# Expert phase: moving the result stores to the ScalarE queue, sharing one list of loop segments between SP and ScalarE, and splitting each combine round into two per-choice halves

A Trainium2 kernel in raw Bass, reviewed for correctness before it was run.

## The reference

~~~python
import numpy as np
import jax
import jax.numpy as jnp
def _softmax(x, axis=-1):
    return jax.nn.softmax(x, axis=axis)
def _gelu(x):
    return jax.nn.gelu(x, approximate=True)
def _silu(x):
    return jax.nn.silu(x)
def _sigmoid(x):
    return jax.nn.sigmoid(x)
def _layernorm(x, axis=-1, eps=1e-05):
    m = jnp.mean(x, axis=axis, keepdims=True)
    v = jnp.var(x, axis=axis, keepdims=True)
    return (x - m) / jnp.sqrt(v + eps)
def _scatter_add(tgt, idx, src, axis=0):
    return tgt.at[idx].add(src)
def _segment_sum(src, seg, n):
    return jax.ops.segment_sum(src, seg, n)
kernel_name = 'mk_adj_ffn_d1_adj_r2_0b26ac'
def setup_inputs(seed: int=0):
    np.random.seed(seed)
    _w = jnp.asarray
    def _rec_inputs():
        import jax
        import jax.numpy as jnp
        _gk = jax.random.key(seed)
        x = -0.0002928 + 1 * jax.random.normal(jax.random.fold_in(_gk, 1), (8, 1024, 128), jnp.float32)
        _w = (1.0 + jnp.arange(1024, dtype=jnp.float32)) ** (-0.5)
        _w = _w / _w.mean()
        _pij = jnp.clip(0.0078125 * _w[:, None] * _w[None, :], 0.0, 1.0)
        _a = jax.random.uniform(jax.random.fold_in(_gk, 2), (8, 1024, 1024)) < _pij
        adj = _a.astype(jnp.int32)
        return (x, adj)
    x, adj = _rec_inputs()
    def _L0_gnn_setup():
        import jax, jax.numpy as jnp
        import numpy as np
        B, N, DIN, DOUT = (16, 512, 128, 128)
        NEG_SLOPE = 0.2
        key = jax.random.key(seed)
        k1, k2, k3, k4 = jax.random.split(key, 4)
        h = jax.random.normal(k1, (B, N, DIN), dtype=jnp.float32)
        adj_mask = jax.random.randint(k2, (B, N, N), 0, 2, dtype=jnp.int32)
        W = jax.random.normal(k3, (DOUT, DIN), dtype=jnp.float32) * (1.0 / np.sqrt(DIN))
        a = jax.random.normal(k4, (2 * DOUT,), dtype=jnp.float32) * (1.0 / np.sqrt(2 * DOUT))
        return {'h': h, 'adj_mask': adj_mask, 'W': W, 'a': a}
    _L0_gnn_all = _L0_gnn_setup()
    _L0_gnn_in = {k: v for k, v in _L0_gnn_all.items() if k in ('W', 'a')}
    del _L0_gnn_all
    def _L0_ffn_setup():
        import jax, jax.numpy as jnp
        import numpy as np
        B, S, D, F, E, K = (8, 1024, 128, 512, 8, 2)
        key = jax.random.key(seed)
        ks = jax.random.split(key, 10)
        s = 0.02
        return {'x': jax.random.normal(ks[0], (B, S, D), dtype=jnp.float32), 'Wr': jax.random.normal(ks[1], (D, E), dtype=jnp.float32) * s, 'W1s': jax.random.normal(ks[2], (D, F), dtype=jnp.float32) * s, 'b1s': jnp.zeros((F,), dtype=jnp.float32), 'W2s': jax.random.normal(ks[3], (F, D), dtype=jnp.float32) * s, 'b2s': jnp.zeros((D,), dtype=jnp.float32), 'W1p': jax.random.normal(ks[4], (E, D, F), dtype=jnp.float32) * s, 'b1p': jnp.zeros((E, F), dtype=jnp.float32), 'W2p': jax.random.normal(ks[5], (E, F, D), dtype=jnp.float32) * s, 'b2p': jnp.zeros((E, D), dtype=jnp.float32)}
    _L0_ffn_all = _L0_ffn_setup()
    _L0_ffn_in = {k: v for k, v in _L0_ffn_all.items() if k in ('Wr', 'W1s', 'b1s', 'W2s', 'b2s', 'W1p', 'b1p', 'W2p', 'b2p')}
    del _L0_ffn_all
    return {'x': x, 'adj': adj, 'L0_gnn_W': _L0_gnn_in['W'], 'L0_gnn_a': _L0_gnn_in['a'], 'L0_ffn_Wr': _L0_ffn_in['Wr'], 'L0_ffn_W1s': _L0_ffn_in['W1s'], 'L0_ffn_b1s': _L0_ffn_in['b1s'], 'L0_ffn_W2s': _L0_ffn_in['W2s'], 'L0_ffn_b2s': _L0_ffn_in['b2s'], 'L0_ffn_W1p': _L0_ffn_in['W1p'], 'L0_ffn_b1p': _L0_ffn_in['b1p'], 'L0_ffn_W2p': _L0_ffn_in['W2p'], 'L0_ffn_b2p': _L0_ffn_in['b2p']}
def reference(x, adj, L0_gnn_W, L0_gnn_a, L0_ffn_Wr, L0_ffn_W1s, L0_ffn_b1s, L0_ffn_W2s, L0_ffn_b2s, L0_ffn_W1p, L0_ffn_b1p, L0_ffn_W2p, L0_ffn_b2p):
    import jax
    import jax.numpy as jnp
    def _L0_gnn_ref(h, adj_mask, W, a):
        import jax, jax.numpy as jnp
        import numpy as np
        B, N, DIN, DOUT = (16, 512, 128, 128)
        NEG_SLOPE = 0.2
        Wh = jnp.einsum('bnd,od->bno', h, W)
        d = Wh.shape[-1]
        a1, a2 = (a[:d], a[d:])
        ei = Wh @ a1
        ej = Wh @ a2
        e = ei[:, :, None] + ej[:, None, :]
        e = jnp.where(e > 0, e, NEG_SLOPE * e)
        e = jnp.where(adj_mask == 0, -jnp.inf, e)
        alpha = jax.nn.softmax(e, axis=-1)
        alpha = jnp.where(jnp.isnan(alpha), 0.0, alpha)
        h_out = jnp.einsum('bij,bjo->bio', alpha, Wh)
        return h_out
    def _L0_ffn_ref(x, Wr, W1s, b1s, W2s, b2s, W1p, b1p, W2p, b2p):
        import jax, jax.numpy as jnp
        import numpy as np
        B, S, D, F, E, K = (8, 1024, 128, 512, 8, 2)
        gelu = lambda t: jax.nn.gelu(t, approximate=False)
        shared = gelu(x @ W1s + b1s) @ W2s + b2s
        rw = jax.nn.softmax(x @ Wr, axis=-1)
        topw, topi = jax.lax.top_k(rw, K)
        topw = topw / jnp.sum(topw, axis=-1, keepdims=True)
        mask = jnp.sum(jax.nn.one_hot(topi, E, dtype=topw.dtype) * topw[..., None], axis=-2)
        h = gelu(jnp.einsum('bsd,edf->bsef', x, W1p) + b1p)
        priv = jnp.einsum('bsef,efd->bsed', h, W2p) + b2p
        routed = jnp.einsum('bsed,bse->bsd', priv, mask)
        return shared + routed
    x = x + _L0_gnn_ref(_layernorm(x, axis=-1), adj, L0_gnn_W, L0_gnn_a)
    x = x + _L0_ffn_ref(_layernorm(x, axis=-1), L0_ffn_Wr, L0_ffn_W1s, L0_ffn_b1s, L0_ffn_W2s, L0_ffn_b2s, L0_ffn_W1p, L0_ffn_b1p, L0_ffn_W2p, L0_ffn_b2p)
    return x
_drawn_inputs = setup_inputs
def setup_inputs(seed=0):
    import zlib
    import numpy as np
    out = dict(_drawn_inputs(seed))
    spreads = {'L0_ffn_b1s': (0.0, 0.376),
     'L0_ffn_b2s': (0.0, 0.1),
     'L0_ffn_b1p': (0.0, 0.513),
     'L0_ffn_b2p': (0.0, 0.1)}
    factors = {}
    for name, (base, spread) in spreads.items():
        noise = np.random.default_rng([zlib.crc32(name.encode()), seed]).standard_normal(out[name].shape)
        drawn = base * np.exp(spread * noise) if base else spread * noise
        out[name] = jnp.asarray(drawn.astype(out[name].dtype))
    for name, factor in factors.items():
        out[name] = (out[name] * factor).astype(out[name].dtype)
    return out
~~~

## The kernel before

This version passed the check below.

Parts that the change does not touch are left out, as marked.

~~~python
from contextlib import ExitStack
import concourse.bass as bass
from concourse import mybir
F32 = mybir.dt.float32
F32R = mybir.dt.float32r
BF16 = mybir.dt.bfloat16
I32 = mybir.dt.int32
U32 = mybir.dt.uint32
ALU = mybir.AluOpType
ACT = mybir.ActivationFunctionType
AX = mybir.AxisListType.X
RMAX = bass.bass_isa.ReduceOp.max
P = 128
SLOPE = 0.2
EPS = 1e-5
TINY = 1e-30
HUGE = 3.0e38
def gnn_moe_layer(nc, x, adj, gnn_W, gnn_a, Wr, W1s, b1s, W2s, b2s, W1p, b1p, W2p, b2p, out):
    NB, N, D = x.shape
    F = W1s.shape[1]
    E = Wr.shape[1]
    NT = N // P
    NC = F // P
    H = 512
    NH = N // H
    T = 512
    TB = T // P
    TSH = T.bit_length() - 1
    GROUPS = [NB - 2, 2]
    assert D == P and N % H == 0 and sum(GROUPS) == NB and 2 * D + 2 * D <= H
    GT = [(2 * g * N - E) // T + E for g in GROUPS]
    REG = [g * N + T for g in GROUPS]
    GBASE = [0, E * REG[0] + T]
    SHARED = GBASE[1] + E * REG[1] + T
    ROWS = SHARED + NB * N
    ST = NB * N // T
    TILE0 = [0, GT[0] + ST]
    NTILES = GT[0] + ST + GT[1]
    COMB = T // P
    ROUNDS = NB * NT // COMB
    ROUNDS_A = GROUPS[0] * NT // COMB
    PAIRS = NTILES // 2 - 2
    COMB_PAIR = PAIRS - ROUNDS_A
    B_PAIR = (TILE0[1] - 4) // 2
    PART0 = [0, GT[0], TILE0[1], NTILES]
    assert NTILES % 2 == 0 and 2 * COMB_PAIR > GT[0] + 2
    GM = max(GT)
    ctx = ExitStack()
    with ctx:
        def sb(name, shape, dt):
            return ctx.enter_context(nc.sbuf_tensor(name, shape, dt))
        def sem(name):
            return ctx.enter_context(nc.semaphore(name))
        def sems(name, n=2):
            return [sem(f"{name}{i}") for i in range(n)]
        bank = [ctx.enter_context(nc.psum_tensor(f"bank{i}", [P, H], F32)) for i in range(8)]
        wsplit = nc.dram_tensor("wsplit", [E + 1, P, 2, 2 * F], F32, kind="Internal").ap()
        xrows = nc.dram_tensor("xrows", [ROWS, D], F32, kind="Internal").ap()
        yrows = [nc.dram_tensor(f"yrows{i}", [n * T, D], F32, kind="Internal").ap()
                 for i, n in enumerate((GT[0], ST, GT[1]))]
        ident = sb("ident", [P, P], F32)
        identb = sb("identb", [P, P], BF16)
# ... lines 63 to 81 left out
        NBR = (E + 1) * (NC + 1)
# ... lines 83 to 102 left out
        R = sb("R", [P, 2, N], F32)
        PT = sb("PT", [P, 2, N], F32)
# ... lines 105 to 156 left out
        yTs = over_masks(T)
        ys = over_masks(2, TB, D)
        g12 = over_masks(COMB, 2, D)
        gsh, oa, ob, ot = (over_masks(COMB, D) for _ in range(4))
        hh = sb("hh", [P, 2, NC, T], F32R)
        hl = sb("hl", [P, 2, NC, T], F32R)
# ... lines 163 to 170 left out
        yTp, xTp, yRp = (bank[4], bank[7]), bank[5], bank[6]
        s_zero, s_iota, s_const = sem("s_zero"), sem("s_iota"), sem("s_const")
        s_par, s_wt, s_wcopy, s_wirep = sem("s_par"), sem("s_wt"), sem("s_wcopy"), sem("s_wirep")
        s_brow, s_bT, s_btab = sem("s_brow"), sem("s_bT"), sem("s_btab")
        s_wraw, s_whi, s_wlo, s_wst = sems("s_wraw"), sem("s_whi"), sem("s_wlo"), sems("s_wst")
        s_x, s_adj, s_msk = sems("s_x"), sems("s_adj"), sem("s_msk")
        s_stat, s_lnsum, s_lnsq, s_var = sems("s_stat"), sems("s_lnsum"), sems("s_lnsq"), sems("s_var")
        s_vareps, s_rstd = sems("s_vareps"), sems("s_rstd")
        s_xn, s_xnt, s_xnT, s_Whp, s_Whc, s_ei = (sem(n) for n in ("s_xn", "s_xnt", "s_xnT", "s_Whp", "s_Whc", "s_ei"))
        s_mx, s_M, s_cM, s_BD, s_nB, s_E1, s_crow = (sem(n) for n in ("s_mx", "s_M", "s_cM", "s_BD", "s_nB", "s_E1", "s_crow"))
        s_mT, s_R, s_PT, s_at = sem("s_mT"), sem("s_R"), sem("s_PT"), sem("s_at")
        s_den, s_rden, s_res = sem("s_den"), sem("s_rden"), sem("s_res")
        s_xn2, s_xn2t, s_x2T, s_lg, s_route, s_mm = (sem(n) for n in ("s_xn2", "s_xn2t", "s_x2T", "s_lg", "s_route", "s_mm"))
        s_yslot = sem("s_yslot")
        s_oh, s_hit, s_gslot = sem("s_oh"), sem("s_hit"), sem("s_gslot")
        s_dm, s_ed, s_gate, s_rank, s_pos, s_slot = (sem(n) for n in ("s_dm", "s_ed", "s_gate", "s_rank", "s_pos", "s_slot"))
        s_carry, s_scat, s_shx = sem("s_carry"), sems("s_scat"), sems("s_shx")
        s_tstep, s_tab, s_tabS, s_tail = sem("s_tstep"), sem("s_tab"), sem("s_tabS"), sem("s_tail")
        s_xin, s_w1, s_w2 = sems("s_xin"), sems("s_w1"), sems("s_w2")
        s_xT, s_xh, s_xl, s_hp, s_hf, s_hh, s_hl = (sem(n) for n in ("s_xT", "s_xh", "s_xl", "s_hp", "s_hf", "s_hh", "s_hl"))
        s_yT, s_yTs, s_yR, s_ys, s_yst = sem("s_yT"), sem("s_yTs"), sem("s_yR"), sem("s_ys"), sems("s_yst")
        s_g, s_gsh, s_oa, s_ob, s_ot, s_out = sems("s_g", COMB), sem("s_gsh"), sem("s_oa"), sem("s_ob"), sem("s_ot"), sem("s_out")
        s_alone = sem("s_alone")
        block = ctx.enter_context(nc.Block())
        def stage1(eng, ahead, attend):
            def at(b):
                return b, b % 2, b // 2
            ahead(at(0))
            attend(at(0), None, at(1))
            attend(at(1), at(0), at(2))
            attend(at(2), at(1), at(3))
            with eng.Fori(1, NB // 2 - 1) as p:
                attend((2 * p + 1, 1, p), (2 * p, 0, p), (2 * p + 2, 0, p + 1))
                attend((2 * p + 2, 0, p + 1), (2 * p + 1, 1, p), (2 * p + 3, 1, p + 1))
            attend(at(NB - 1), at(NB - 2), None)
            attend(None, at(NB - 1), None)
        def stage2(step, loop):
            for k in range(4):
                step(k, k % 2)
            loop()
            for k in range(NTILES - 2, NTILES + 2):
                step(k, k % 2)
        def alone(eng):
            eng.sem_inc(s_alone, 1)
        def isint(v):
            return isinstance(v, int)
        @block.sync
        def _(sp):
            sp.dma_start(Wg[:, :], gnn_W).then_inc(s_par, 16)
            with nc.allow_non_contiguous_dma(reason="256 values once"):
                sp.dma_start(acol[:, :], gnn_a.rearrange("(k o) -> o k", k=2)).then_inc(s_par, 16)
            sp.dma_start(Wr_sb[:, :], Wr).then_inc(s_par, 16)
            def load_x(b, q, half):
                if not (isint(half) and half == 0):
                    sp.wait_ge(s_x[q], 16 * half)
                    alone(sp)
                sp.dma_start(res[:, bass.ds(b * NT, NT), :], x[b].rearrange("(t p) d -> p t d", p=P)).then_inc(s_x[q], 16)
            load_x(0, 0, 0)
            load_x(1, 1, 0)
# ... lines 230 to 233 left out
            sp.dma_start(brow[n1 + E:NBR, :], b2s.rearrange("(a p) -> a p", a=1)).then_inc(s_brow, 16)
            with sp.Fori(1, NB // 2) as h:
                load_x(2 * h, 0, h)
                load_x(2 * h + 1, 1, h)
            def raw_weights(e):
                if e >= 2:
                    sp.wait_ge(s_wlo, e - 1)
                src1, src2 = (W1p[e], W2p[e]) if e < E else (W1s, W2s)
                sp.dma_start(wraw[:, e % 2, 0, :], src1).then_inc(s_wraw[e % 2], 16)
                sp.dma_start(wraw[:, e % 2, 1, :].rearrange("p (c d) -> p c d", c=NC),
# ... lines 244 to 251 left out
            for g in range(2):
                r = GBASE[g] + E * REG[g]
                sp.dma_start(xrows[r:r + T, :].rearrange("(k p) d -> p k d", p=P), zrow[:, :, :]).then_inc(s_tail, 16)
            def store_x2(b, q, half):
                sp.wait_ge(s_xn2, b + 1)
                alone(sp)
                if not (isint(half) and half == 0):
                    sp.wait_ge(s_shx[q], 16 * half)
                    alone(sp)
                sp.dma_start(xrows[bass.ds(SHARED + b * N, N), :].rearrange("(t p) d -> p t d", p=P),
# ... lines 262 to 267 left out
            def tails(g):
                sp.wait_ge(s_tab, g + 1)
                for e in range(E):
                    r = sp.value_load(tab_tail[0:1, g, e:e + 1], min_val=0, max_val=ROWS - T)
                    sp.dma_start(xrows[bass.ds(r, T), :].rearrange("(k p) d -> p k d", p=P),
                                 zrow[:, :, :]).then_inc(s_tail, 16)
            def filled(g):
                for q in range(2):
                    sp.wait_ge(s_scat[q], 16 * 2 * NT * sum(GROUPS[:g + 1]) // 2)
                sp.wait_ge(s_tail, 16 * (2 + E * (g + 1)))
            def load_rows(k, r):
                if not (isint(k) and k < 2):
                    sp.wait_ge(s_xT, k - 1)
                    alone(sp)
                row = sp.value_load(tab_x[0:1, bass.ds(k, 1)], min_val=0, max_val=ROWS - T)
                sp.dma_start(xs[:, r, :, :], xrows[bass.ds(row, T), :].rearrange("(k p) d -> p k d", p=P)).then_inc(s_xin[r], 16)
            def load_w1(k, r):
                e = sp.value_load(tab_e[0:1, bass.ds(k, 1)], min_val=0, max_val=E)
                if not (isint(k) and k < 2):
                    sp.wait_ge(s_hp, NC * (k - 1))
                    alone(sp)
                sp.dma_start(w1[:, r, :].bitcast(F32), wsplit[e, :, 0, :]).then_inc(s_w1[r], 16)
                if not (isint(k) and k < 2):
                    sp.wait_ge(s_hf, NC * (k - 1))
                    alone(sp)
                sp.dma_start(b1[:, r, :], b1t[:, e, :]).then_inc(s_w1[r], 16)
            def load_w2(k, r):
                e = sp.value_load(tab_e[0:1, bass.ds(k, 1)], min_val=0, max_val=E)
                if not (isint(k) and k < 2):
                    sp.wait_ge(s_yT, k - 1)
                    alone(sp)
                sp.dma_start(w2[:, r, :].bitcast(F32), wsplit[e, :, 1, :]).then_inc(s_w2[r], 16)
                if not (isint(k) and k < 2):
                    sp.wait_ge(s_yTs, k - 1)
                    alone(sp)
                sp.dma_start(b2[:, r, :], b2t[:, bass.ds(e, 1)]).then_inc(s_w2[r], 16)
            def store_y(k, r, half, part):
                sp.wait_ge(s_ys, k + 1)
                alone(sp)
                if not (isint(half) and half == 0):
                    sp.wait_ge(s_yst[r], 16 * half)
                    alone(sp)
                sp.dma_start(yrows[part][bass.ds((k - PART0[part]) * T, T), :].rearrange("(k p) d -> p k d", p=P),
                             ys[:, r, :, :]).then_inc(s_yst[r], 16)
            def part_of(k):
                return sum(k >= p for p in PART0[1:3])
            def step(k, r):
                h = k // 2 if isint(k) else None
                if isint(k):
                    if k + 1 < NTILES:
                        load_w1(k + 1, 1 - r)
                    if k < NTILES:
                        load_w2(k, r)
                    if k + 2 < NTILES:
                        load_rows(k + 2, r)
                    if k >= 2:
                        store_y(k - 2, r, h - 1, part_of(k - 2))
            def shared_rows(c, stored):
                if not (isint(c) and c == 0):
                    sp.wait_ge(s_oa, c)
                    alone(sp)
                for r in range(2):
                    sp.wait_ge(s_yst[r], 16 * stored)
                    alone(sp)
                sp.dma_start(gsh[:, :, :], yrows[1][bass.ds(c * T, T), :].rearrange("(k p) d -> p k d", p=P)).then_inc(s_gsh, 16)
            def store_out(c):
                sp.wait_ge(s_ot, c + 1)
                alone(sp)
                sp.dma_start(out.rearrange("b n d -> (b n) d")[bass.ds(c * T, T), :].rearrange("(k p) d -> p k d", p=P),
                             ot[:, :, :]).then_inc(s_out, 16)
            tails(0)
            filled(0)
            sp.wait_ge(s_mT, NB * NT)
            sp.wait_ge(s_wst[0], 16 * (E // 2 + 1))
            sp.wait_ge(s_wst[1], 16 * (E // 2))
            sp.wait_ge(s_btab, 1)
            sp.wait_ge(s_tabS, 2)
            load_rows(0, 0)
            load_rows(1, 1)
            load_w1(0, 0)
            step(0, 0)
            step(1, 1)
            store_x2(NB - 2, 0, NB // 2 - 1)
            store_x2(NB - 1, 1, NB // 2 - 1)
            tails(1)
            def pair(m, comb, first):
                if comb:
                    shared_rows(m - COMB_PAIR, m)
                load_w1(2 * m + 3, 1)
                load_w2(2 * m + 2, 0)
                load_rows(2 * m + 4, 0)
                store_y(2 * m, 0, m, part_of(2 * first))
                load_w1(2 * m + 4, 0)
                load_w2(2 * m + 3, 1)
                load_rows(2 * m + 5, 1)
                store_y(2 * m + 1, 1, m, part_of(2 * first + 1))
                if comb and first > COMB_PAIR:
                    store_out(m - COMB_PAIR - 1)
            for q in range(2):
                sp.wait_ge(s_shx[q], 16 * (NB // 2))
            assert COMB_PAIR < B_PAIR < PAIRS
            edges = {0, 1, COMB_PAIR, COMB_PAIR + 1, B_PAIR, PAIRS}
            for p in PART0[1:3]:
                edges |= {p // 2, (p + 1) // 2}
            edges = sorted(edges)
            for lo, hi in zip(edges, edges[1:]):
                if lo == B_PAIR:
                    filled(1)
                if hi - lo == 1:
                    pair(lo, lo >= COMB_PAIR, lo)
                else:
                    with sp.Fori(lo, hi) as m:
                        pair(m, lo >= COMB_PAIR, lo)
            store_out(ROUNDS_A - 1)
            for k in range(NTILES - 2, NTILES + 2):
                step(k, k % 2)
            for c in range(ROUNDS_A, ROUNDS):
                shared_rows(c, NTILES // 2)
                store_out(c)
            sp.wait_ge(s_out, 16 * ROUNDS)
        @block.gpsimd
        def _(pool):
            pool.memset(ident[:, :], 0.0)
            pool.memset(identb[:, :], 0.0)
            pool.memset(before[:, :], 0.0)
            pool.memset(onesb[:, :], 1.0)
            pool.memset(onesf[:, :], 1.0)
            pool.memset(zero_e[:, :], 0.0)
            pool.memset(minus_half[:, :], -0.5)
            pool.memset(coefM[:, 0:1], -1.0)
            pool.memset(coefM[:, 1:2], -SLOPE)
            pool.memset(coefM[:, 2:3], SLOPE - 1.0)
# ... lines 400 to 415 left out
            pool.tensor_copy(iota_t[:, :, :], iota_ti[:, :, :]).then_inc(s_const, 1)
            s0, s1 = GT[0], GT[0] + ST
            pool.iota(tab_x[:, s0:s1], [[T, ST]], base=SHARED, channel_multiplier=0).then_inc(s_tabS, 1)
            pool.iota(tab_e[:, s0:s1], [[0, ST]], base=E, channel_multiplier=0).then_inc(s_tabS, 1)
            def load_adj(b, q, half):
                if not (isint(b) and b < 2):
                    pool.wait_ge(s_mT, NT * (b - 1))
                    pool.wait_ge(s_adj[q], 32 * half)
                for k in range(2):
                    pool.dma_start(adjm[:, q, k * NT // 2:(k + 1) * NT // 2, :],
# ... lines 426 to 433 left out
            def batch_max(b):
                pool.wait_ge(s_mx, b + 1)
                if not (isint(b) and b == 0):
                    pool.wait_ge(s_cM, b)
                alone(pool)
                pool.partition_all_reduce(Mb[:, :], mx[:, :], P, RMAX).then_inc(s_M, 1)
            def scatter(b, q):
                pool.wait_ge(s_slot, b + 1)
                pool.wait_ge(s_xn2, b + 1)
                alone(pool)
                for c in range(2):
                    for t in range(NT):
                        pool.indirect_dma_start(xrows, bass.IndirectOffsetOnAxis(ap=sslot[:, q, c, t:t + 1], axis=0),
                                                xn2[:, q, t, :], None).then_inc(s_scat[q], 16)
            def ahead(nxt):
                b, q, half = nxt
                rstd(0, b)
                batch_max(b)
            def attend(cur, fin, nxt):
                if nxt:
                    load_adj(*nxt)
                if fin:
                    rstd(1, fin[0])
                if nxt:
                    rstd(0, nxt[0])
                if nxt:
                    batch_max(nxt[0])
                if fin:
                    scatter(fin[0], fin[1])
            load_adj(0, 0, 0)
            stage1(pool, ahead, attend)
            def gather(c, part):
                for i in range(COMB):
                    if not (isint(c) and c == 0):
                        pool.wait_ge(s_ot, c)
                        pool.wait_ge(s_g[i], 32 * c)
                    alone(pool)
                    for ch in range(2):
                        pool.indirect_dma_start(g12[:, i, ch, :], None, yrows[part],
                                                bass.IndirectOffsetOnAxis(ap=gslot[:, ch, i:i + 1], axis=0)).then_inc(s_g[i], 16)
            def load_slots(c):
                if not (isint(c) and c == 0):
                    for i in range(COMB):
                        pool.wait_ge(s_g[i], 32 * c)
                pool.tensor_copy(gslot[:, :, :], slots[:, :, bass.ds(c * COMB, COMB)]).then_inc(s_gslot, 1)
                pool.wait_ge(s_gslot, c + 1)
            pool.wait_ge(s_yslot, 2)
            for r in range(2):
                pool.wait_ge(s_yst[r], 16 * ((GT[0] + 1 - r) // 2))
            load_slots(0)
            gather(0, 0)
            with pool.Fori(1, ROUNDS_A) as c:
                load_slots(c)
                gather(c, 0)
            for r in range(2):
                pool.wait_ge(s_yst[r], 16 * (NTILES // 2))
            with pool.Fori(ROUNDS_A, ROUNDS) as c:
                load_slots(c)
                gather(c, 2)
        @block.tensor
        def _(pe):
            pe.wait_ge(s_const, 1)
            pe.wait_ge(s_par, 48)
            pe.transpose(tp[0][:, 0:P], Wg[:, :], ident[:, :])
            pe.matmul(ws[:, 0:2], Wg[:, :], acol[:, :], start=True, stop=True).then_inc(s_wt, 1)
            pe.wait_ge(s_brow, 64)
            pe.transpose(tp[1][:, 0:NBR], brow[:, :], ident[0:NBR, 0:NBR]).then_inc(s_bT, 1)
            pe.wait_ge(s_wirep, 1)
            pe.wait_ge(s_btab, 1)
            def project(b, q):
# ... lines 504 to 513 left out
                for g in range(3):
# ... lines 515 to 522 left out
                    if g < 2:
                        pe.matmul(tp[g][:, :], wirep[:, :], xnT[:, g * H:(g + 1) * H], start=True, stop=True).then_inc(s_ei, 1)
            def mask_T(b, q, jt):
                n = NT * b + jt
# ... lines 527 to 553 left out
            def logits(b):
                pe.wait_ge(s_x2T, 2 * b + 2)
                pe.wait_ge(s_Whc, 3 * NB if isint(b) and b == NB - 1 else 3 * (b + 2))
                if not (isint(b) and b == 0):
                    pe.wait_ge(s_carry, b + 2 if isint(b) and b > GROUPS[0] else b + 1)
                for t in range(NT):
                    i = pe.matmul(lgp[:, t, :], x2T[:, t * P:(t + 1) * P], Wr_sb[:, :], start=True, stop=True)
# ... lines 561 to 592 left out
            def rows_T(k, r):
                pe.wait_ge(s_xin[r], 16 * (k // 2 + 1) if isint(k) else 16 * half_of[0])
                if not (isint(k) and k == 0):
                    pe.wait_ge(s_xl, k)
# ... lines 597 to 599 left out
            def up(k, r, c):
                if c == 0:
                    pe.wait_ge(s_w1[r], 32 * (k // 2 + 1) if isint(k) else 32 * half_of[1])
                    pe.wait_ge(s_xl, k + 1)
                if not (isint(k) and k == 0):
                    pe.wait_ge(s_hf, NC * (k - 1) + c + 1)
                f = slice(c * P, (c + 1) * P)
                split_product(hps[c][:, :], w1[:, r, f], w1[:, r, F:][:, f], xh[:, r, :], xl[:, r, :], True, True).then_inc(s_hp, 1)
            def down(k, r, c):
                pe.wait_ge(s_hl, NC * k + c + 1)
                if c == 0:
                    pe.wait_ge(s_w2[r], 32 * (k // 2 + 1) if isint(k) else 32 * half_of[2])
                    if not (isint(k) and k < 2):
                        pe.wait_ge(s_yTs, k - 1)
# ... lines 614 to 617 left out
            def rows_back(k):
                pe.wait_ge(s_yTs, k + 1)
                if not (isint(k) and k == 0):
                    pe.wait_ge(s_ys, k)
                for t in range(TB):
                    i = pe.transpose(yRp[:, t * P:(t + 1) * P], yTs[:, t * P:(t + 1) * P], ident[:, :])
                i.then_inc(s_yR, 1)
            half_of = [None, None, None]
            def step(k, r):
                static = isint(k)
                for c in range(NC):
# ... lines 629 to 634 left out
                    if not static or 1 <= k <= NTILES:
                        down(k - 1, 1 - r, c)
            def loop():
                with pe.Fori(1, PAIRS) as m:
                    half_of[:] = [m + 2, m + 2, m + 1]
# ... lines 640 to 647 left out
        def _(act):
# ... lines 649 to 725 left out
                    act.wait_ge(s_hp, NC * (k - 1))
                copy(xh[:, r, :], xTp[:, :]).then_inc(s_xh, 1)
            def gelu(k, r, c):
                act.wait_ge(s_hp, NC * k + c + 1)
                if not (isint(k) and NC * k + c < 2):
                    act.wait_ge(s_hl, NC * k + c - 1)
                act.activation(hf[:, c % 2, :], hps[c][:, :], ACT.Gelu, bias=b1[:, r, c:c + 1]).then_inc(s_hf, 1)
            def result(k, r):
                act.wait_ge(s_yT, k + 1)
                if not (isint(k) and k == 0):
                    act.wait_ge(s_yR, k)
                act.activation(yTs[:, :], yTp[r][:, :], ACT.Identity, bias=b2[:, r, :]).then_inc(s_yTs, 1)
            def rows_out(k, r, half):
                act.wait_ge(s_yR, k + 1)
                if not (isint(k) and k < 2):
                    act.wait_ge(s_yst[r], 16 * half)
                copy(ys[:, r, :, :], yRp[:, :].rearrange("p (t d) -> p t d", d=D)).then_inc(s_ys, 1)
            def step(k, r, half):
                static = isint(k)
                if not static or 2 <= k:
                    result(k - 2, r)
                for c in range(NC):
                    if not static or k < NTILES:
                        gelu(k, r, c)
                    if c == 1 and (not static or k + 1 < NTILES):
                        x_high(k + 1, 1 - r)
                    if c == 3 and (not static or k >= 2):
                        rows_out(k - 2, r, half - 1)
            def loop():
                with act.Fori(1, PAIRS) as m:
                    step(2 * m + 2, 0, m + 1)
                    step(2 * m + 3, 1, m + 1)
            x_high(0, 0)
            stage2(lambda k, r: step(k, r, k // 2), loop)
        @block.vector
        def _(dve):
            dve.wait_ge(s_const, 1)
            dve.wait_ge(s_zero, 1)
            dve.tensor_copy(carry[:, :], base[:, 0, :]).then_inc(s_carry, 1)
            def ln_stats(k, b, src):
                L = lnt[:, k]
                alone(dve)
                for t in range(NT):
                    i = dve.bn_stats(stat[:, k, t, :], src(t))
                i.then_inc(s_stat[k], 1)
                dve.wait_ge(s_stat[k], b + 1)
# ... lines 772 to 774 left out
                dve.wait_ge(s_lnsum[k], b + 1)
                dve.tensor_scalar(L[:, 5, :], L[:, 0, :], 0.5, None, ALU.mult)
                dve.tensor_tensor(L[:, 3, :], L[:, 1, :], L[:, 1, :], ALU.mult).then_inc(s_lnsq[k], 1)
                dve.wait_ge(s_lnsq[k], b + 1)
# ... lines 779 to 784 left out
            def rows(b):
                return lambda t: res[:, b * NT + t, :]
            def norm1_stats(b, q, half):
                dve.wait_ge(s_x[q], 16 * (half + 1))
                ln_stats(0, b, rows(b))
            def norm1(b):
                if not (isint(b) and b == 0):
                    dve.wait_ge(s_xnt, 2 * b)
                ln_apply(0, b, rows(b), lambda t: xn[:, t, :], s_xn)
            def mask(b, q, half):
                dve.wait_ge(s_adj[q], 32 * (half + 1))
                dve.tensor_scalar(adjm[:, q, :, :], adjm[:, q, :, :], 0.0, None, ALU.not_equal).then_inc(s_msk, 1)
            def factors(b, q):
                dve.wait_ge(s_Whc, 3 * b + 3)
# ... lines 799 to 802 left out
                if not (isint(b) and b == 0):
                    dve.wait_ge(s_E1, 2 * b)
                dve.tensor_scalar(cM[:, :], coefM[:, :], Mb[:, 0:1], None, ALU.mult).then_inc(s_cM, 1)
                dve.wait_ge(s_BD, b + 1)
                dve.tensor_scalar(nBc[:, q, :], Bc[:, q, :], -1.0, None, ALU.mult).then_inc(s_nB, 1)
                dve.wait_ge(s_E1, 2 * b + 2)
                dve.tensor_scalar(crow[:, q, :], crow[:, q, :], 1.0, None, ALU.min).then_inc(s_crow, 1)
            def soft(b, q, jt):
                n = NT * b + jt
# ... lines 812 to 832 left out
            def norm2_stats(b):
                dve.wait_ge(s_res, b + 1)
                ln_stats(1, b, rows(b))
            def norm2(b, q, half):
                if not (isint(half) and half == 0):
                    dve.wait_ge(s_scat[q], 16 * 2 * NT * half)
                    dve.wait_ge(s_shx[q], 16 * half)
                ln_apply(1, b, rows(b), lambda t: xn2[:, q, t, :], s_xn2)
            def over_e(v):
                return v.rearrange("p (t a) -> p t a", a=1).broadcast_to([P, NT, E])
            def route(b):
# ... lines 844 to 850 left out
                for c in range(2):
# ... lines 852 to 856 left out
                    if c == 0:
                        dve.tensor_tensor(oh[:, c, :, :], cand[:, :, :], over_e(first[:, :]), ALU.is_equal).then_inc(s_oh, 1)
                        dve.wait_ge(s_oh, 2 * b + 1)
                        link(dve.scalar_tensor_tensor(Ls[:, 1, :, :], oh[:, 0, :, :], -HUGE, Ls[:, 0, :, :], ALU.mult, ALU.add), 6)
                    else:
                        dve.tensor_tensor(oh[:, c, :, :], cand[:, :, :], over_e(first[:, :]), ALU.is_equal).then_inc(s_oh, 1)
                        dve.wait_ge(s_oh, 2 * b + 2)
                dve.tensor_tensor(mm[:, :, :], oh[:, 0, :, :], oh[:, 1, :, :], ALU.add).then_inc(s_mm, 1)
                dve.tensor_tensor(dm[:, :], m12[:, 1, :], m12[:, 0, :], ALU.subtract).then_inc(s_dm, 1)
            def queue(b, q):
                dve.wait_ge(s_ed, b + 1)
                dve.tensor_scalar(ed1[:, :], ed[:, :], 1.0, None, ALU.add).then_inc(s_gate, 1)
                dve.wait_ge(s_gate, 3 * b + 1)
                dve.reciprocal(gates[:, 0, bass.ds(b * NT, NT)], ed1[:, :]).then_inc(s_gate, 1)
                dve.wait_ge(s_gate, 3 * b + 2)
                dve.tensor_tensor(gates[:, 1, bass.ds(b * NT, NT)], ed[:, :], gates[:, 0, bass.ds(b * NT, NT)], ALU.mult).then_inc(s_gate, 1)
                dve.wait_ge(s_rank, b + 1)
                start = carry[:, :].rearrange("p (a e) -> p a e", a=1).broadcast_to([P, NT, E])
# ... lines 875 to 877 left out
                for c in range(2):
                    i = dve.tensor_tensor(hit[:, c, :, :], oh[:, c, :, :], pos[:, :, :], ALU.mult)
                i.then_inc(s_hit, 1)
                dve.wait_ge(s_hit, 2 * b + 1)
                dve.tensor_reduce(slotf[:, :, :], hit[:, :, :, :], AX, ALU.add).then_inc(s_hit, 1)
                dve.wait_ge(s_hit, 2 * b + 2)
                dve.tensor_copy(sslot[:, q, :, :], slotf[:, :, :])
                dve.tensor_copy(slotall[:, :, bass.ds(b * NT, NT)], slotf[:, :, :]).then_inc(s_slot, 1)
            def tables(g):
                n = GT[g]
                t0 = TILE0[g]
                steps = [(17 + 2 * E) * g]
                def link(i):
                    i.then_inc(s_tstep, 1)
                    steps[0] += 1
                    dve.wait_ge(s_tstep, steps[0])
                dve.wait_ge(s_carry, 1 + sum(GROUPS[:g + 1]) + g)
                rowc = carry[:, :]
                link(dve.tensor_copy(tab_tail[:, g, :], rowc))
# ... lines 897 to 910 left out
                link(dve.tensor_scalar(tab_x[:, t0:t0 + n], tv[:, 4, 0:n], float(GBASE[g] + E * REG[g]), None, ALU.min))
                dve.tensor_scalar(tab_e[:, t0:t0 + n], tv[:, 0, 0:n], float(E - 1), None, ALU.min).then_inc(s_tab, 1)
                dve.tensor_copy(carry[:, :], base[:, 1, :]).then_inc(s_carry, 1)
                u0, u1 = (sum(GROUPS[:i]) * NT for i in (g, g + 1))
# ... lines 915 to 917 left out
                for e in range(E):
                    link(dve.tensor_scalar(slotmv[:, 1, :, u0:u1], choice[:, :, u0:u1], float(e - E), cnt[:, 4, e:e + 1], ALU.is_equal, ALU.mult))
                    link(dve.tensor_tensor(slotmv[:, 0, :, u0:u1], slotmv[:, 0, :, u0:u1], slotmv[:, 1, :, u0:u1], ALU.add))
                dve.tensor_copy(slots[:, :, u0:u1], slotmv[:, 0, :, u0:u1]).then_inc(s_yslot, 1)
            def split_weights(e):
                dve.wait_ge(s_whi, e + 1)
# ... lines 924 to 967 left out
            def h_split(k, r, c):
                dve.wait_ge(s_hf, NC * k + c + 1)
                if c == 0 and not (isint(k) and k < 2):
                    dve.wait_ge(s_yT, k - 1)
                dve.tensor_copy(hh[:, r, c, :], hf[:, c % 2, :]).then_inc(s_hh, 1)
                dve.wait_ge(s_hh, NC * k + c + 1)
                dve.tensor_tensor(hl[:, r, c, :], hf[:, c % 2, :], hh[:, r, c, :].bitcast(F32), ALU.subtract).then_inc(s_hl, 1)
            def step(k, r):
                static = isint(k)
                for c in range(NC):
                    if not static or k < NTILES:
                        h_split(k, r, c)
                    if c == 1 and (not static or k + 1 < NTILES):
                        x_low(k + 1, 1 - r)
            def combine(c):
                dve.wait_ge(s_gsh, 16 * (c + 1))
                dve.tensor_tensor(oa[:, :, :], gsh[:, :, :], res[:, bass.ds(c * COMB, COMB), :], ALU.add).then_inc(s_oa, 1)
                dve.wait_ge(s_oa, c + 1)
                for i in range(COMB):
                    dve.wait_ge(s_g[i], 32 * (c + 1))
                    x = dve.scalar_tensor_tensor(ob[:, i, :], g12[:, i, 0, :], gates[:, 0, bass.ds(c * COMB + i, 1)],
                                                 oa[:, i, :], ALU.mult, ALU.add)
                x.then_inc(s_ob, 1)
                dve.wait_ge(s_ob, c + 1)
                if not (isint(c) and c == 0):
                    dve.wait_ge(s_out, 16 * c)
                for i in range(COMB):
                    x = dve.scalar_tensor_tensor(ot[:, i, :], g12[:, i, 1, :], gates[:, 1, bass.ds(c * COMB + i, 1)],
                                                 ob[:, i, :], ALU.mult, ALU.add)
                x.then_inc(s_ot, 1)
            def loop():
                with dve.Fori(1, COMB_PAIR) as m:
                    step(2 * m + 2, 0)
                    step(2 * m + 3, 1)
                step(2 * COMB_PAIR + 2, 0)
                step(2 * COMB_PAIR + 3, 1)
                combine(0)
                with dve.Fori(COMB_PAIR + 1, PAIRS) as m:
                    step(2 * m + 2, 0)
                    step(2 * m + 3, 1)
                    combine(m - COMB_PAIR)
            x_low(0, 0)
            stage2(step, loop)
            with dve.Fori(ROUNDS_A, ROUNDS) as c:
                combine(c)
_INS = ["x", "adj", "L0_gnn_W", "L0_gnn_a", "L0_ffn_Wr", "L0_ffn_W1s", "L0_ffn_b1s", "L0_ffn_W2s", "L0_ffn_b2s",
        "L0_ffn_W1p", "L0_ffn_b1p", "L0_ffn_W2p", "L0_ffn_b2p"]
def kernel(**inputs):
    import numpy as _np
    import concourse.bacc as _bacc
    from concourse import mybir as _mybir
    from concourse.bass_utils import run_bass_kernel_spmd as _run
    nc = _bacc.Bacc("TRN2", target_bir_lowering=False, num_devices=1)
    arrays, args = {}, []
    for name in _INS:
        a = _np.ascontiguousarray(inputs[name])
        arrays[f"in_{name}_dram"] = a
        args.append(nc.dram_tensor(f"in_{name}_dram", a.shape, _mybir.dt.from_np(a.dtype), kind="ExternalInput").ap())
    args.append(nc.dram_tensor("out_0_dram", inputs["x"].shape, _mybir.dt.float32, kind="ExternalOutput").ap())
    gnn_moe_layer(nc, *args)
    r = _run(nc, [arrays], core_ids=[0])
    return r.results[0]["out_0_dram"]
~~~

## The change

The change takes the stores of finished expert tiles off the SP queue and issues them from ScalarE, straight after the copy that fills `ys`, so that SP's prefetches no longer wait behind results. SP and ScalarE walk the tile pairs through one helper, `pairs`, over a common `edges` list, which keeps the choice of `yrows` part static in each segment. The gathers are regrouped by expert choice, with one semaphore per choice. VectorE's combine is split in two halves placed after the two tiles of a pair, and the shared rows are fetched one round ahead.

~~~diff
--- before.py
+++ after.py
@@ -42,9 +42,13 @@
     PAIRS = NTILES // 2 - 2
     COMB_PAIR = PAIRS - ROUNDS_A
     B_PAIR = (TILE0[1] - 4) // 2
     PART0 = [0, GT[0], TILE0[1], NTILES]
-    assert NTILES % 2 == 0 and 2 * COMB_PAIR > GT[0] + 2
+    assert NTILES % 2 == 0 and 2 * COMB_PAIR > GT[0] + 2 and COMB_PAIR < B_PAIR < PAIRS
+    edges = {1, COMB_PAIR, COMB_PAIR + 1, B_PAIR, B_PAIR + 1, PAIRS}
+    for p in PART0[1:3]:
+        edges |= {p // 2, (p + 1) // 2}
+    edges = sorted(edges)
     GM = max(GT)
     ctx = ExitStack()
     with ctx:
         def sb(name, shape, dt):
@@ -181,16 +185,16 @@
         s_mT, s_R, s_PT, s_at = sem("s_mT"), sem("s_R"), sem("s_PT"), sem("s_at")
         s_den, s_rden, s_res = sem("s_den"), sem("s_rden"), sem("s_res")
         s_xn2, s_xn2t, s_x2T, s_lg, s_route, s_mm = (sem(n) for n in ("s_xn2", "s_xn2t", "s_x2T", "s_lg", "s_route", "s_mm"))
         s_yslot = sem("s_yslot")
-        s_oh, s_hit, s_gslot = sem("s_oh"), sem("s_hit"), sem("s_gslot")
+        s_oh, s_hit, s_gslot = sem("s_oh"), sem("s_hit"), sems("s_gslot")
         s_dm, s_ed, s_gate, s_rank, s_pos, s_slot = (sem(n) for n in ("s_dm", "s_ed", "s_gate", "s_rank", "s_pos", "s_slot"))
         s_carry, s_scat, s_shx = sem("s_carry"), sems("s_scat"), sems("s_shx")
         s_tstep, s_tab, s_tabS, s_tail = sem("s_tstep"), sem("s_tab"), sem("s_tabS"), sem("s_tail")
         s_xin, s_w1, s_w2 = sems("s_xin"), sems("s_w1"), sems("s_w2")
         s_xT, s_xh, s_xl, s_hp, s_hf, s_hh, s_hl = (sem(n) for n in ("s_xT", "s_xh", "s_xl", "s_hp", "s_hf", "s_hh", "s_hl"))
         s_yT, s_yTs, s_yR, s_ys, s_yst = sem("s_yT"), sem("s_yTs"), sem("s_yR"), sem("s_ys"), sems("s_yst")
-        s_g, s_gsh, s_oa, s_ob, s_ot, s_out = sems("s_g", COMB), sem("s_gsh"), sem("s_oa"), sem("s_ob"), sem("s_ot"), sem("s_out")
+        s_g, s_gsh, s_oa, s_ob, s_ot, s_out = sems("s_g"), sem("s_gsh"), sem("s_oa"), sem("s_ob"), sem("s_ot"), sem("s_out")
         s_alone = sem("s_alone")
         block = ctx.enter_context(nc.Block())
         def stage1(eng, ahead, attend):
             def at(b):
@@ -209,8 +213,17 @@
                 step(k, k % 2)
             loop()
             for k in range(NTILES - 2, NTILES + 2):
                 step(k, k % 2)
+        def pairs(eng, body):
+            for lo, hi in zip(edges, edges[1:]):
+                if hi - lo == 1:
+                    body(lo, lo)
+                else:
+                    with eng.Fori(lo, hi) as m:
+                        body(m, lo)
+        def part_of(k):
+            return sum(k >= p for p in PART0[1:3])
         def alone(eng):
             eng.sem_inc(s_alone, 1)
         def isint(v):
             return isinstance(v, int)
@@ -300,29 +313,15 @@
                 if not (isint(k) and k < 2):
                     sp.wait_ge(s_yTs, k - 1)
                     alone(sp)
                 sp.dma_start(b2[:, r, :], b2t[:, bass.ds(e, 1)]).then_inc(s_w2[r], 16)
-            def store_y(k, r, half, part):
-                sp.wait_ge(s_ys, k + 1)
-                alone(sp)
-                if not (isint(half) and half == 0):
-                    sp.wait_ge(s_yst[r], 16 * half)
-                    alone(sp)
-                sp.dma_start(yrows[part][bass.ds((k - PART0[part]) * T, T), :].rearrange("(k p) d -> p k d", p=P),
-                             ys[:, r, :, :]).then_inc(s_yst[r], 16)
-            def part_of(k):
-                return sum(k >= p for p in PART0[1:3])
             def step(k, r):
-                h = k // 2 if isint(k) else None
-                if isint(k):
-                    if k + 1 < NTILES:
-                        load_w1(k + 1, 1 - r)
-                    if k < NTILES:
-                        load_w2(k, r)
-                    if k + 2 < NTILES:
-                        load_rows(k + 2, r)
-                    if k >= 2:
-                        store_y(k - 2, r, h - 1, part_of(k - 2))
+                if k + 1 < NTILES:
+                    load_w1(k + 1, 1 - r)
+                if k < NTILES:
+                    load_w2(k, r)
+                if k + 2 < NTILES:
+                    load_rows(k + 2, r)
             def shared_rows(c, stored):
                 if not (isint(c) and c == 0):
                     sp.wait_ge(s_oa, c)
                     alone(sp)
@@ -349,42 +348,33 @@
             step(1, 1)
             store_x2(NB - 2, 0, NB // 2 - 1)
             store_x2(NB - 1, 1, NB // 2 - 1)
             tails(1)
-            def pair(m, comb, first):
-                if comb:
-                    shared_rows(m - COMB_PAIR, m)
+            def pair(m, first):
+                if first == COMB_PAIR:
+                    shared_rows(0, m)
+                if first == B_PAIR and isint(m):
+                    filled(1)
                 load_w1(2 * m + 3, 1)
                 load_w2(2 * m + 2, 0)
                 load_rows(2 * m + 4, 0)
-                store_y(2 * m, 0, m, part_of(2 * first))
+                if first > COMB_PAIR:
+                    store_out(m - COMB_PAIR - 1)
                 load_w1(2 * m + 4, 0)
                 load_w2(2 * m + 3, 1)
                 load_rows(2 * m + 5, 1)
-                store_y(2 * m + 1, 1, m, part_of(2 * first + 1))
-                if comb and first > COMB_PAIR:
-                    store_out(m - COMB_PAIR - 1)
+                if first >= COMB_PAIR:
+                    shared_rows(m - COMB_PAIR + 1, m)
             for q in range(2):
                 sp.wait_ge(s_shx[q], 16 * (NB // 2))
-            assert COMB_PAIR < B_PAIR < PAIRS
-            edges = {0, 1, COMB_PAIR, COMB_PAIR + 1, B_PAIR, PAIRS}
-            for p in PART0[1:3]:
-                edges |= {p // 2, (p + 1) // 2}
-            edges = sorted(edges)
-            for lo, hi in zip(edges, edges[1:]):
-                if lo == B_PAIR:
-                    filled(1)
-                if hi - lo == 1:
-                    pair(lo, lo >= COMB_PAIR, lo)
-                else:
-                    with sp.Fori(lo, hi) as m:
-                        pair(m, lo >= COMB_PAIR, lo)
+            pairs(sp, pair)
+            for k in range(NTILES - 2, NTILES):
+                step(k, k % 2)
             store_out(ROUNDS_A - 1)
-            for k in range(NTILES - 2, NTILES + 2):
-                step(k, k % 2)
             for c in range(ROUNDS_A, ROUNDS):
-                shared_rows(c, NTILES // 2)
                 store_out(c)
+                if c + 1 < ROUNDS:
+                    shared_rows(c + 1, NTILES // 2)
             sp.wait_ge(s_out, 16 * ROUNDS)
         @block.gpsimd
         def _(pool):
             pool.memset(ident[:, :], 0.0)
@@ -462,34 +452,27 @@
                     scatter(fin[0], fin[1])
             load_adj(0, 0, 0)
             stage1(pool, ahead, attend)
             def gather(c, part):
-                for i in range(COMB):
+                for ch in range(2):
                     if not (isint(c) and c == 0):
-                        pool.wait_ge(s_ot, c)
-                        pool.wait_ge(s_g[i], 32 * c)
+                        pool.wait_ge((s_ob, s_ot)[ch], c)
+                        pool.wait_ge(s_g[ch], 16 * COMB * c)
+                    pool.tensor_copy(gslot[:, ch, :], slots[:, ch, bass.ds(c * COMB, COMB)]).then_inc(s_gslot[ch], 1)
+                    pool.wait_ge(s_gslot[ch], c + 1)
                     alone(pool)
-                    for ch in range(2):
+                    for i in range(COMB):
                         pool.indirect_dma_start(g12[:, i, ch, :], None, yrows[part],
-                                                bass.IndirectOffsetOnAxis(ap=gslot[:, ch, i:i + 1], axis=0)).then_inc(s_g[i], 16)
-            def load_slots(c):
-                if not (isint(c) and c == 0):
-                    for i in range(COMB):
-                        pool.wait_ge(s_g[i], 32 * c)
-                pool.tensor_copy(gslot[:, :, :], slots[:, :, bass.ds(c * COMB, COMB)]).then_inc(s_gslot, 1)
-                pool.wait_ge(s_gslot, c + 1)
+                                                bass.IndirectOffsetOnAxis(ap=gslot[:, ch, i:i + 1], axis=0)).then_inc(s_g[ch], 16)
             pool.wait_ge(s_yslot, 2)
             for r in range(2):
                 pool.wait_ge(s_yst[r], 16 * ((GT[0] + 1 - r) // 2))
-            load_slots(0)
             gather(0, 0)
             with pool.Fori(1, ROUNDS_A) as c:
-                load_slots(c)
                 gather(c, 0)
             for r in range(2):
                 pool.wait_ge(s_yst[r], 16 * (NTILES // 2))
             with pool.Fori(ROUNDS_A, ROUNDS) as c:
-                load_slots(c)
                 gather(c, 2)
         @block.tensor
         def _(pe):
             pe.wait_ge(s_const, 1)
@@ -734,14 +717,18 @@
                 act.wait_ge(s_yT, k + 1)
                 if not (isint(k) and k == 0):
                     act.wait_ge(s_yR, k)
                 act.activation(yTs[:, :], yTp[r][:, :], ACT.Identity, bias=b2[:, r, :]).then_inc(s_yTs, 1)
-            def rows_out(k, r, half):
+            def rows_out(k, r, half, part):
                 act.wait_ge(s_yR, k + 1)
                 if not (isint(k) and k < 2):
                     act.wait_ge(s_yst[r], 16 * half)
                 copy(ys[:, r, :, :], yRp[:, :].rearrange("p (t d) -> p t d", d=D)).then_inc(s_ys, 1)
-            def step(k, r, half):
+                act.wait_ge(s_ys, k + 1)
+                alone(act)
+                act.dma_start(yrows[part][bass.ds((k - PART0[part]) * T, T), :].rearrange("(k p) d -> p k d", p=P),
+                              ys[:, r, :, :]).then_inc(s_yst[r], 16)
+            def step(k, r, half, part=None):
                 static = isint(k)
                 if not static or 2 <= k:
                     result(k - 2, r)
                 for c in range(NC):
@@ -749,15 +736,14 @@
                         gelu(k, r, c)
                     if c == 1 and (not static or k + 1 < NTILES):
                         x_high(k + 1, 1 - r)
                     if c == 3 and (not static or k >= 2):
-                        rows_out(k - 2, r, half - 1)
-            def loop():
-                with act.Fori(1, PAIRS) as m:
-                    step(2 * m + 2, 0, m + 1)
-                    step(2 * m + 3, 1, m + 1)
+                        rows_out(k - 2, r, half - 1, part_of(k - 2) if static else part)
+            def pair(m, first):
+                step(2 * m + 2, 0, m + 1, part_of(2 * first))
+                step(2 * m + 3, 1, m + 1, part_of(2 * first + 1))
             x_high(0, 0)
-            stage2(lambda k, r: step(k, r, k // 2), loop)
+            stage2(lambda k, r: step(k, r, k // 2), lambda: pairs(act, pair))
         @block.vector
         def _(dve):
             dve.wait_ge(s_const, 1)
             dve.wait_ge(s_zero, 1)
@@ -978,39 +964,44 @@
                     if not static or k < NTILES:
                         h_split(k, r, c)
                     if c == 1 and (not static or k + 1 < NTILES):
                         x_low(k + 1, 1 - r)
-            def combine(c):
+            def combine_first(c):
                 dve.wait_ge(s_gsh, 16 * (c + 1))
                 dve.tensor_tensor(oa[:, :, :], gsh[:, :, :], res[:, bass.ds(c * COMB, COMB), :], ALU.add).then_inc(s_oa, 1)
                 dve.wait_ge(s_oa, c + 1)
+                dve.wait_ge(s_g[0], 16 * COMB * (c + 1))
                 for i in range(COMB):
-                    dve.wait_ge(s_g[i], 32 * (c + 1))
                     x = dve.scalar_tensor_tensor(ob[:, i, :], g12[:, i, 0, :], gates[:, 0, bass.ds(c * COMB + i, 1)],
                                                  oa[:, i, :], ALU.mult, ALU.add)
                 x.then_inc(s_ob, 1)
+            def combine_second(c):
                 dve.wait_ge(s_ob, c + 1)
+                dve.wait_ge(s_g[1], 16 * COMB * (c + 1))
                 if not (isint(c) and c == 0):
                     dve.wait_ge(s_out, 16 * c)
                 for i in range(COMB):
                     x = dve.scalar_tensor_tensor(ot[:, i, :], g12[:, i, 1, :], gates[:, 1, bass.ds(c * COMB + i, 1)],
                                                  ob[:, i, :], ALU.mult, ALU.add)
                 x.then_inc(s_ot, 1)
+            def pair(m, combine):
+                step(2 * m + 2, 0)
+                if combine:
+                    combine_first(m - COMB_PAIR)
+                step(2 * m + 3, 1)
+                if combine:
+                    combine_second(m - COMB_PAIR)
             def loop():
                 with dve.Fori(1, COMB_PAIR) as m:
-                    step(2 * m + 2, 0)
-                    step(2 * m + 3, 1)
-                step(2 * COMB_PAIR + 2, 0)
-                step(2 * COMB_PAIR + 3, 1)
-                combine(0)
+                    pair(m, False)
+                pair(COMB_PAIR, True)
                 with dve.Fori(COMB_PAIR + 1, PAIRS) as m:
-                    step(2 * m + 2, 0)
-                    step(2 * m + 3, 1)
-                    combine(m - COMB_PAIR)
+                    pair(m, True)
             x_low(0, 0)
             stage2(step, loop)
             with dve.Fori(ROUNDS_A, ROUNDS) as c:
-                combine(c)
+                combine_first(c)
+                combine_second(c)
 _INS = ["x", "adj", "L0_gnn_W", "L0_gnn_a", "L0_ffn_Wr", "L0_ffn_W1s", "L0_ffn_b1s", "L0_ffn_W2s", "L0_ffn_b2s",
         "L0_ffn_W1p", "L0_ffn_b1p", "L0_ffn_W2p", "L0_ffn_b2p"]
 def kernel(**inputs):
     import numpy as _np
~~~

## The check

The check is the build for the chip, then a run in the instruction-level simulator with its race detector on. The run must end, and the outputs must be finite and agree with the reference within bounds. The ways it can end:

A. it passes
B. a data race: two accesses to the same memory (SBUF, PSUM or DRAM) that nothing orders, a PSUM bank conflict among them
C. a semaphore race: a wait that different increments can meet, or an increment or clear that is not ordered with a wait and can change what the wait sees
D. deadlock or hang: instructions wait on each other for ever, whether the build finds the cycle, the simulator stops, or the run times out
E. NaN or inf turns up in an output or on the way
F. wrong values: finite, but they differ from the reference by more than the check allows
G. a read of memory that was never written or still holds another tile's data, or an access out of bounds
H. the build refuses the kernel: no space, an operand or instruction that the hardware rules do not allow, or a check of the builder such as low-precision accumulation
I. the chip stops the program with an error

## The review, before the run

Constants first. `GT` = [31, 15], `ST` = 16, `NTILES` = 62, `ROUNDS` = 16, `ROUNDS_A` = 12, `PAIRS` = 29, `COMB_PAIR` = 17, `B_PAIR` = 21, `PART0` = [0, 31, 47, 62]. The new `edges` are 1, 15, 16, 17, 18, 21, 22, 23, 24, 29.

**Least trusted: SP's trip range.** SP's old edges held 0, and the shared list starts at 1. That suits ScalarE, whose `stage2` emits steps 0 to 3 before its loop, and whose `pair(m)` covers steps 2m+2 and 2m+3. SP does not use `stage2`. It emits only `step(0, 0)` and `step(1, 1)`, then `pairs(sp, pair)`.

- `step(0)` issues `load_w1(1)`, `load_w2(0)` and `load_rows(2)`.
- `step(1)` issues `load_w1(2)`, `load_w2(1)` and `load_rows(3)`.
- `pair(1)` starts with `load_w1(5, 1)`, `load_w2(4, 0)` and `load_rows(6, 0)`.

The old `pair(0)` issued `load_w1(3)`, `load_w2(2)`, `load_rows(4)`, `load_w1(4)`, `load_w2(3)` and `load_rows(5)`. Nothing issues these now.

Follow the counts.
- PE `up(3, 1, 0)` waits `s_w1[1]` >= 32 * (3 // 2 + 1) = 64. Only tile 1 has been loaded into slot 1, so the semaphore holds 32.
- `s_hp` therefore stops at 12, after tiles 0, 1 and 2.
- SP's next load is `load_w1(5, 1)`, which first waits `s_hp` >= NC * (5 - 1) = 16.
- PE waits for SP and SP waits for PE.
- ScalarE's `gelu(3, 1, 0)` waits `s_hp` >= 13 and VectorE waits on `s_hf`. Pool waits on `s_yst[0]` >= 256.

`down(2)` would starve too: it needs `s_w2[0]` >= 64, and only 32 arrives. The same holds for `rows_T(4)`, which needs `s_xin[0]` >= 48 and gets 32. No other engine issues these loads, so the cycle cannot break.

**Does anything fail earlier?** The layer-one phase is unchanged. Before the stall, the new code that runs is ScalarE's store of tile 0. It follows `act.wait_ge(s_ys, k + 1)`, so the copy into `ys` has landed. A later `rows_out` into the same slot waits on `s_yst[r]`. No race there.

**Build.** Part indices are static per segment: pair 15 covers tiles 30 and 31, parts 0 and 1, and pair 23 covers 46 and 47. The integer path uses `part_of(k - 2)` and agrees. The semaphore total drops by one.

**Later code, checked as if the loads existed.**
- `gsh`: `shared_rows(c)` waits `s_oa` >= c. At pair m it reads tile 15 + m, and the `s_yst` wait of 16 * m per slot covers tiles up to 2m - 1, enough from m = 16. Rounds 0 to 12 come from the pairs and 13 to 15 from the tail.
- `g12` and `gslot`: choice 0 is refilled after `s_ob` >= c and choice 1 after `s_ot` >= c. Both wait for the full `16 * COMB * c`, so a partial completion cannot satisfy them.
- `ot`: `combine_second(c)` waits `s_out` >= 16 * c. `store_out` runs in order from rounds 0 to 15.
- `filled(1)` runs at pair 21, before `load_rows(47)`, the first tile of the second group.
- VectorE takes combine rounds 0 to 11 in pairs 17 to 28, and 12 to 15 at the end.
- The arithmetic of the combine is unchanged, so numerics are not in question.

Chances: A 2%, B 1%, C 1%, D 93%, E 0.5%, F 1%, G 0.5%, H 1%, I 0%.

Forecast: D.

## The result

The version deadlocked.

~~~text
DeadlockException: Deadlock detected!
simulate(): machine quiescent with 5 timeline(s) still parked — deadlock:
  core 0 I-2614: parked on SemWait { wait: SyncWait { sync_type: semaphore, id: 196, ant_name: Some("s_yst0"), wait_mode: sem_ge_imm, wait_value: Some(256), wait_reg: None }, receive_overhead_ns: 8 }
  core 0 I-4234: parked on SemWait { wait: SyncWait { sync_type: semaphore, id: 182, ant_name: Some("s_w11"), wait_mode: sem_ge_imm, wait_value: Some(64), wait_reg: None }, receive_overhead_ns: 12 }
  core 0 I-5011: parked on SemWait { wait: SyncWait { sync_type: semaphore, id: 188, ant_name: Some("s_hp"), wait_mode: sem_ge_imm, wait_value: Some(13), wait_reg: None }, receive_overhead_ns: 4 }
  core 0 I-639: parked on SemWait { wait: SyncWait { sync_type: semaphore, id: 188, ant_name: Some("s_hp"), wait_mode: sem_ge_reg, wait_value: None, wait_reg: Some("SP_tmp_636") }, receive_overhead_ns: 0 }
  core 0 I-7326: parked on SemWait { wait: SyncWait { sync_type: semaphore, id: 189, ant_name: Some("s_hf"), wait_mode: sem_ge_imm, wait_value: Some(13), wait_reg: None }, receive_overhead_ns: 11 }
  Core 0: PE waits for SP, SP waits for PE.
  The program has branches, so an instruction said to be still to come may never run.
  Core 0: PE is stuck at I-4234 (EventSemaphore, just before kernel.py:573): s_w11 (Sem182) is 32 and must be >= 64. SP I-644 (DMACopy, kernel.py:302) would add 16, but comes 2 instructions after I-639, where SP is stuck; 19 more instructions would add to it.
  Core 0: SP is stuck at I-639 (EventSemaphore, just before kernel.py:302): s_hp (Sem188) is 12 and must be >= 16. PE I-4237 (Matmult, kernel.py:575) would add 1, but comes 3 instructions after I-4234, where PE is stuck; 19 more instructions would add to it.
  Core 0: PL is stuck at I-2614 (EventSemaphore, just before kernel.py:460): s_yst0 (Sem196) is 16 and must be >= 256. ACT I-5086 (DMACopy, kernel.py:728) would add 16, but comes 37 instructions after I-5011, where ACT is stuck; 10 more instructions would add to it.
  Core 0: ACT is stuck at I-5011 (EventSemaphore, just before kernel.py:715): s_hp (Sem188) is 12 and must be >= 13. PE I-4237 (Matmult, kernel.py:575) would add 1, but comes 3 instructions after I-4234, where PE is stuck; 19 more instructions would add to it.
  Core 0: DVE is stuck at I-7326 (EventSemaphore, just before kernel.py:958): s_hf (Sem189) is 12 and must be >= 13. ACT I-5012 (Activation, kernel.py:715) would add 1, but comes 1 instruction after I-5011, where ACT is stuck; 83 more instructions would add to it.
~~~

## The repair

A later version passed the same check. Against the failing version:

~~~diff
--- before.py
+++ after.py
@@ -360,18 +360,20 @@
                 if first > COMB_PAIR:
                     store_out(m - COMB_PAIR - 1)
                 load_w1(2 * m + 4, 0)
                 load_w2(2 * m + 3, 1)
                 load_rows(2 * m + 5, 1)
                 if first >= COMB_PAIR:
                     shared_rows(m - COMB_PAIR + 1, m)
             for q in range(2):
                 sp.wait_ge(s_shx[q], 16 * (NB // 2))
+            step(2, 0)
+            step(3, 1)
             pairs(sp, pair)
             for k in range(NTILES - 2, NTILES):
                 step(k, k % 2)
             store_out(ROUNDS_A - 1)
             for c in range(ROUNDS_A, ROUNDS):
                 store_out(c)
                 if c + 1 < ROUNDS:
                     shared_rows(c + 1, NTILES // 2)
             sp.wait_ge(s_out, 16 * ROUNDS)
~~~

## Why

The fault is the trip range that SP inherits. The old `edges` in SP held 0: `edges = {0, 1, COMB_PAIR, COMB_PAIR + 1, B_PAIR, PAIRS}`. The shared list starts at 1: `edges = {1, COMB_PAIR, COMB_PAIR + 1, B_PAIR, B_PAIR + 1, PAIRS}`. A start of 1 fits ScalarE, because `stage2` emits `step` for k = 0 to 3 before its loop. SP does not use `stage2`. It emits `step(0, 0)` and `step(1, 1)` and then goes to `pairs(sp, pair)`.

SP's `pair(m, first)` loads `load_w1(2 * m + 3, 1)`, `load_w2(2 * m + 2, 0)`, `load_rows(2 * m + 4, 0)`, `load_w1(2 * m + 4, 0)`, `load_w2(2 * m + 3, 1)` and `load_rows(2 * m + 5, 1)`. With m = 0 these are W1 of tiles 3 and 4, W2 of tiles 2 and 3, and rows of tiles 4 and 5. In the failing version no line issues any of these six loads.

The counts then run as follows.

- `load_w1` adds 32 to `s_w1[r]`, 16 for the weights and 16 for the bias. Slot 1 receives tile 1 only, so `s_w1[1]` stands at 32.
- Tiles 0, 1 and 2 have their W1, so PE completes their up products and `s_hp` reaches 3 * NC = 12.
- PE's next wait is `pe.wait_ge(s_w1[r], 32 * (k // 2 + 1) ...)` for k = 3, r = 1, which is 64. The tool shows I-4234 on `s_w11`, 32 against 64.
- SP's first load in trip m = 1 is `load_w1(5, 1)`. Before its DMA it runs `sp.wait_ge(s_hp, NC * (k - 1))`, which is 16. The tool shows I-639, 12 against 16.

In code order, PE's wait I-4234 stands before I-4237, the matmul that would raise `s_hp`. SP's wait I-639 stands before I-644, the DMA that would raise `s_w11`. PE therefore waits for SP, SP waits for PE, and neither can move.

The other three parked engines follow from this. ScalarE in `gelu(3, 1, 0)` needs `s_hp` at 13. VectorE in `h_split(3, 1, 0)` needs `s_hf` at 13. GpSimd needs `s_yst0` at 256 and sees 16, the store of tile 0 alone.

The tool names I-644 as an instruction that would add to `s_w11`. That DMA carries tile 5's weights, so it is not the missing load. Dropping SP's guard on `s_hp` would be no cure: the bias load behind it still waits for `s_hf` at 16, and with that guard gone too the count could reach 64 with the wrong tile in slot 1 (not run).

The repair adds `step(2, 0)` and `step(3, 1)` just before `pairs(sp, pair)`. `step(2, 0)` issues `load_w1(3, 1)`, `load_w2(2, 0)` and `load_rows(4, 0)`. `step(3, 1)` issues `load_w1(4, 0)`, `load_w2(3, 1)` and `load_rows(5, 1)`. These are the six missing loads, in the order in which the old `pair(0)` issued them. Their own waits can be met: `load_w1(3, 1)` needs `s_hp` at 8 and `load_w1(4, 0)` needs 12.

This cures the fault, because it restores the transfers and relaxes no wait. Those two lines are the whole printed repair. The stores on ScalarE, the per-choice gathers and the split combine were left as they were and passed, so they had no part in the deadlock.

Giving SP its own list that starts at 0 should serve as well (not run).

## On a chip

The fault would do harm on a chip: the loads are absent from SP's program, so the two waits can never be met and the run would hang until the execution timeout. This rests on the code's counts and on the Trainium skill's page on debugging hangs, which lists an unsatisfiable set of semaphore waits as a kernel-level cause; no chip run is shown.

## The review in hindsight

The review forecast D and found the cause. The step that decided it was setting the first trip of the shared list against what each engine emits before it: "SP's old edges held 0, and the shared list starts at 1", and then "SP does not use `stage2`." It listed the loads of the old `pair(0)` and found that no line issued them any more.

Its numbers match the tool: `s_w1[1]` at 32 against 64, `s_hp` stopped at 12 with SP needing 16, ScalarE needing 13, and GpSimd waiting for 256 on `s_yst[0]`. It also asked whether anything in the changed code could fail before the stall, and answered with the `s_ys` wait in front of ScalarE's store.

Its checks of the later code, such as `gsh`, `g12` and the part indices, could not be tested by the failing run. The repaired version passed with that code unchanged, which agrees with them. No real flaw shows in it.

## What to carry to other kernels

When engines come to share one list of loop segments, write down for each engine which tiles its prologue covers, which its first trip covers and which its epilogue covers, and check that they meet without a gap. A start that fits one engine need not fit another, because their prologues may end at different steps: here ScalarE emits steps 0 to 3 before its loop, while SP emitted 0 and 1. A missing prefetch shows in the counts: add up the increments that a slot's semaphore gets from the loads that are really emitted, and compare the sum with the consumer's wait for the first tiles.
